# A change to a kernel

A Trainium2 kernel in raw Bass. Each change is traced through the code before it is run; then its result is given, and at the end why.

## The kernel

This version passes the check below. Parts that the changes do not touch are left out, as marked.

~~~python
import concourse.bass as bass
from concourse import mybir
from contextlib import ExitStack
F32 = mybir.dt.float32
BF16 = mybir.dt.bfloat16
I32 = mybir.dt.int32
ALU = mybir.AluOpType
ACT = mybir.ActivationFunctionType
P = 128
def sweep(eng, count, unroll, stages, reach=2, until=None):
    def static_step(s):
        for lag, stage in stages:
            if 0 <= s - lag < count:
                stage(s - lag, (s - lag) % unroll, (s - lag) // unroll)
    turns = (count - 1) // unroll
    first = -(-(max(lag for lag, _ in stages) + reach) // unroll)
    for s in range(first * unroll):
        static_step(s)
    with eng.Fori(first, turns) as i:
        for u in range(unroll):
            for lag, stage in stages:
                stage(i * unroll + (u - lag), (u - lag) % unroll, i if u >= lag else i - 1)
    for s in range(turns * unroll, until or count + max(lag for lag, _ in stages)):
        static_step(s)
def straight(count, stages):
    for s in range(count + max(lag for lag, _ in stages)):
        for lag, stage in stages:
            if 0 <= s - lag < count:
                stage(s - lag)
def apart(eng):
    eng.nop(nofuse=True)
def later(item, n):
    return not isinstance(item, int) or item >= n
def gnn_kernel(nc, x_in, src_in, dst_in, ea_in, rule_in, w0_in, bias_in, beta_in, w1_in, a_in, out):
    N, D = x_in.shape
    E = src_in.shape[0]
    PH = rule_in.shape[0]
    DB = D // PH
    HD = a_in.shape[0] // 2
    H = D // HD
    GB = 4
    GE = GB * P
    RING = 8
    NG = -(-E // (GE * RING)) * RING
    NB = NG * GB
    CT = -(-NB // P)
    FULL = E // P
    NT = -(-N // P)
    LAST = N - (NT - 1) * P
    NBAT = -(-NT // GB)
    TW = D + 2 * H
# ... lines 52 to 55 left out
    WIN = GE
    HALF = RING // 2
    OFF = 512
    WXB = 4
# ... lines 60 to 65 stand in the diff
        def sb(name, shape, dt=F32):
            return ctx.enter_context(nc.sbuf_tensor(name, shape, dt))
        def sem(name):
            return ctx.enter_context(nc.semaphore(name))
# ... lines 70 to 77 stand in the diff
        iota_f = sb("iota_f", [P, P])
        group_pick = sb("group_pick", [P, P])
        head_mask = sb("head_mask", [P, H])
        head_spread = sb("head_spread", [H, D])
# ... lines 82 to 87 stand in the diff
        phm_neg = sb("phm_neg", [P, D])
        spare = sb("spare", [1, 1])
        rule_rep = sb("rule_rep", [P, PH, PH])
# ... lines 91 to 97 left out
        flag_b = sb("flag_b", [P, CT, P], BF16)
        blk_f = sb("blk_f", [P, CT, 3])
        blk_pair = sb("blk_pair", [P, 2, CT])
        blk_i = sb("blk_i", [2 * CT, P], I32)
        blk_row = sb("blk_row", [1, 2, CT * P], I32)
        packed = sb("packed", [1, CT * P // GB], I32)
# ... lines 104 to 125 stand in the diff
        acc = sb("acc", [P, 2, N + WIN])
        h_rows = acc[:, 0, 0:NBAT * GE].rearrange("p (b t d) -> p b t d", b=NBAT, d=D)
# ... lines 128 to 134 stand in the diff
        scale = sb("scale", [P, RING])
        carried = sb("carried", [P, 2])
# ... lines 137 to 143 stand in the diff
        logit_v = sb("logit_v", [P, GB * H])
        logit = sb("logit", [P, WGT, GB * H])
        logit_d = sb("logit_d", [P, 2, GB * H])
        dst_i, src_i = (over(b).bitcast(I32) for b in (pos, fin))
        down, around = over(elu_e)[:, 0, :], over(elu_e)[:, 1, :]
        dst_f, src_f, start_f = (over(b) for b in (aggT, hT, seg_max))
        sums = ctx.enter_context(nc.psum_tensor("sums", [P, 2, 2, WIN], F32))
        shift_psum = sums[:, 1, 0, :]
        wgt_psum = sums[:, 1, 1, :]
        head_wgt = sums[:, 1, 0, 0:GB * H]
        head_run = sums[0:H, 1, 1, :]
# ... lines 155 to 160 stand in the diff
        prev_psum = bank[3][:, GE - 2 * CT:GE - CT]
        LDX = 7
        const_ready = sem("const_ready")
# ... lines 164 to 167 left out
        shifts_made = sem("shifts_made")
        weights_in = sem("weights_in")
        x_loaded = sems("x_loaded", LDX)
# ... lines 171 to 177 stand in the diff
        src_out = sem("src_out")
        key_T = sem("key_T")
# ... lines 180 to 210 left out
        mid_hT_psum = sem("mid_hT_psum")
        mid_hT = sem("mid_hT")
# ... lines 213 to 219 stand in the diff
        fin_neg = sem("fin_neg")
        fin_exp = sem("fin_exp")
# ... lines 222 to 225 left out
        out_stored = sems("out_stored", 4)
        def layer_sems(k):
# ... lines 228 to 235 stand in the diff
                headed=sem(f"headed{k}"),
                added=sem(f"added{k}"),
# ... lines 238 to 242 left out
                onehots=sem(f"onehots{k}"),
                onehotsT=sem(f"onehotsT{k}"),
                spread=sem(f"spread{k}"),
                targets=sem(f"targets{k}"),
                logits=sem(f"logits{k}"),
# ... lines 248 to 253 left out
        L0, L1 = layer_sems(0), layer_sems(1)
        TABLE_BANKS = ((0, GB), (GB, CT))
        W_DMA = 3 + 2 * PH + H
        self_res = sem("self_res")
        packed_ready = sem("packed_ready")
        def sweep_edges(eng, stages, until=None):
            sweep(eng, NG, RING, stages, reach=RING, until=until)
# ... lines 261 to 297 left out
        def offsets(eng, g):
            word = eng.value_load(packed[0:1, bass.ds(g, 1)], min_val=0, max_val=(WIN - P) * (1 + OFF + OFF * OFF))
            parts = (word % OFF, word // OFF % OFF, word // (OFF * OFF))
            return [0] + [nc.s_assert_within(eng.snap(x), 0, WIN - P, skip_runtime_bounds_check_because=
                                             "9 bits each, made by a min with WIN - P") for x in parts]
        @block.sync
        def _(sp):
# ... lines 305 to 350 left out
            def load_lists(g, s, use, k):
# ... lines 352 to 363 left out
                sp.dma_start(meta_g[:, half, :], meta[:, bass.ds(g, HALF), :]).then_inc(k["listed"][s // HALF], 16)
            def load_flags(g, s, k, rows):
                if later(g, RING):
                    sp.wait_ge(k["dropped"], g - (RING - HALF))
                    apart(sp)
                run = flag_dram[bass.ds(g * GE, HALF * GE + 1)].rearrange("(a e) -> a e", a=1)
                sp.dma_start(flags[0:rows, s // HALF, :], run.to_broadcast([rows, HALF * GE + 1])
                             ).then_inc(k["flagged"][s // HALF], 16)
# ... lines 372 to 377 left out
            def load_rows(g, s, use):
                if later(g, RING):
                    sp.wait_ge(L0["multiplied"], g - (RING - 1))
                if isinstance(g, int) and (g + 1) * GE > E:
                    whole = (E - g * GE) // P
                    rest = E - g * GE - whole * P
# ... lines 384 to 387 left out
                    if rest > 0:
                        sp.dma_start(msg[0:rest, s, whole, 0:D], ea_in[E - rest:E, :]).then_inc(L0["loaded"][s], 16)
                else:
                    sp.dma_start(msg[:, s, :, 0:D],
                                 ea_in[bass.ds(g * GE, GE), :].rearrange("(b p) d -> p b d", p=P)
                                 ).then_inc(L0["loaded"][s], 16)
            def flags0(g, s, use):
                if s % HALF == 0:
# ... lines 396 to 403 stand in the diff
            sp.dma_start(flag_dram[ct * P * P:NB * P + P].rearrange("(c e) -> c e", e=P),
# ... lines 405 to 411 stand in the diff
            sp.dma_start(meta_g[:, 0:HALF, GB:2 * GB], meta[:, 0:HALF, GB:2 * GB]).then_inc(first_keys, 16)
            sp.wait_ge(flags_stored, 32)
# ... lines 414 to 419 stand in the diff
            load_lists(0, 0, 0, L1)
            def store_wx(b, u, use):
                sp.wait_ge(mid_wx, b + 1)
                if isinstance(b, int) and b == NBAT - 1:
                    sp.dma_start(wx_dram[b * GE:N, :], msg[0:LAST, u, 0, :]).then_inc(wx_stored[u], 16)
                else:
# ... lines 426 to 444 stand in the diff
            sweep_edges(sp, [(0, load1), (2, flags1)])
            def store_out(b):
                t, r = extent(b)
                sp.wait_ge(fin_out, b + 1)
                if t == 1:
                    sp.dma_start(out[b * GE:N, :], res[0:r, b % FIN, 0:D]).then_inc(out_stored[b % FIN], 16)
# ... lines 451 to 456 left out
        def loads0(g):
            if (g + 1) * GE <= E:
                return 1
            left = max(E - g * GE, 0)
            return (left >= P) + (left % P > 0)
        @block.gpsimd
        def _(pool):
            pool.memset(dst_i[:, CT - 1, :], NOWHERE).then_inc(pads_in, 1)
            pool.memset(src_i[:, CT - 1, :], 0).then_inc(pads_in, 1)
            pool.memset(over(elu_e)[:, 0:2, :], 0.0).then_inc(shifts_made, 1)
            pool.memset(ident[:, :], 0.0).then_inc(self_pool, 1)
# ... lines 468 to 472 left out
            pool.affine_select(out=ident[:, :], in_=ident[:, :], pattern=[[-1, P]], compare_op=ALU.not_equal,
                               fill=1.0, base=0, channel_multiplier=1).then_inc(self_pool, 1)
            pool.affine_select(out=group_pick[:, :].rearrange("p (g b) -> p g b", b=GB),
                               in_=group_pick[:, :].rearrange("p (g b) -> p g b", b=GB),
                               pattern=[[-GB, P // GB], [0, GB]], compare_op=ALU.not_equal,
                               fill=1.0, base=0, channel_multiplier=1).then_inc(self_pool, 1)
            pool.affine_select(out=head_pick[:, :], in_=head_pick[:, :], pattern=[[-HD, H]], compare_op=ALU.not_equal,
                               fill=1.0, base=0, channel_multiplier=1).then_inc(self_pool, 1)
            pool.affine_select(out=head_mask[:, :], in_=head_mask[:, :], pattern=[[-HD, H]], compare_op=ALU.is_ge,
                               fill=0.0, base=0, channel_multiplier=1).then_inc(self_pool, 1)
            pool.affine_select(out=head_spread[:, :], in_=head_spread[:, :], pattern=[[1, D]], compare_op=ALU.is_ge,
                               fill=0.0, base=0, channel_multiplier=-HD).then_inc(self_pool, 1)
            pool.wait_ge(shifts_made, 1)
            pool.affine_select(out=down, in_=down, pattern=[[-1, P]], compare_op=ALU.not_equal,
                               fill=1.0, base=1, channel_multiplier=1).then_inc(shifts_made, 1)
            pool.affine_select(out=around, in_=around, pattern=[[P, P]], compare_op=ALU.not_equal,
                               fill=1.0, base=1 - P, channel_multiplier=1).then_inc(shifts_made, 1)
            pool.wait_ge(self_pool, 10)
            pool.affine_select(out=head_mask[:, :], in_=head_mask[:, :], pattern=[[HD, H]], compare_op=ALU.is_ge,
                               fill=0.0, base=HD - 1, channel_multiplier=-1).then_inc(self_pool, 1)
# ... lines 493 to 504 stand in the diff
                wait_row_batch(pool, b)
                tiles = nodes[:, b * GB:(b + 1) * GB, :]
                pool.tensor_tensor(tiles, tiles, h_rows[:, b, :, :], ALU.add).then_inc(pool_sum, 1)
            pool.wait_ge(h_stored, 16 * NBAT)
            def gather0(g, s, use):
                if isinstance(g, int) and g < HALF:
# ... lines 511 to 516 stand in the diff
                    pool.wait_ge(L0["listed"][1], 16 * (use + 1))
                if later(g, HRING):
                    pool.wait_ge(L0["lifted"], g - (HRING - 1))
                apart(pool)
                for b in range(GB):
                    n = real_rows(g, b)
                    if n:
                        pool.indirect_dma_start(hg[0:n, s % HRING, b, :], None, h_dram,
                                                bass.IndirectOffsetOnAxis(ap=meta_g[0:n, s, b:b + 1], axis=0)
                                                ).then_inc(L0["gathered"][s % HRING], 16)
# ... lines 527 to 530 left out
            pool.wait_ge(L0["dropped"], NG)
# ... lines 532 to 535 left out
            def near0(b):
                w = LAST if b == NBAT - 1 else GE
                seed = logs(b)[:, 0:w]
                pool.wait_ge(mid_seed, b + 1)
                if b >= 2:
                    pool.wait_ge(mid_lifted, b - 1)
                pool.tensor_tensor(diff[:, b % 2, 0:w], acc[:, 1, b * GE:b * GE + w], seed, ALU.mult).then_inc(mid_near, 1)
# ... lines 543 to 548 stand in the diff
                    pool.wait_ge(L1["multiplied"], g - (RING - 1))
                apart(pool)
                for b in range(GB):
                    n = real_rows(g, b)
                    if n:
                        pool.indirect_dma_start(msg[0:n, s, b, :], None, wx_dram,
                                                bass.IndirectOffsetOnAxis(ap=meta_g[0:n, s, b:b + 1], axis=0)
                                                ).then_inc(L1["gathered"][s], 16)
            for u in range(WXB):
                pool.wait_ge(wx_stored[u], 16 * ((NBAT - 1 - u) // WXB + 1))
            sweep_edges(pool, [(0, gather1)])
            def residual_sum(b):
                t, r = extent(b)
                tiles = above[0:r, b % FIN, 0:t * D]
                if b in POOL_RELU:
# ... lines 564 to 566 left out
                    pool.tensor_scalar(tiles, ring_h[0:r, b % HRING, 0:t * D], 0.0, None, ALU.max).then_inc(fin_cut, 1)
# ... lines 568 to 574 left out
        def _(act):
# ... lines 576 to 579 left out
            def load_list(flat, tile, done):
                act.dma_start(tile[:, 0:ct, :], flat[0:ct * P * P].rearrange("(t c e) -> c t e", c=P, e=P)).then_inc(done, 16)
                act.dma_start(tile[0:tail, ct, :], rows(flat, ct * P * P, tail)).then_inc(done, 16)
# ... lines 583 to 706 left out
            def h1(b):
                if b >= 2:
                    act.wait_ge(mid_hT_psum, b - 1)
                for t in range(1 if b == NBAT - 1 else GB):
                    n = b * GB + t
                    ins = act.activation(hn[:, b % 2, t, :], nodes[:, n, :], ACT.Relu,
                                         bias=norm[:, 1, n:n + 1], scale=norm[:, 0, n:n + 1])
                ins.then_inc(mid_h, 1)
            straight(NBAT, [(0, h1)])
            def weigh1(g, s, use):
# ... lines 717 to 720 left out
                if later(g, WGT):
                    act.wait_ge(L1["summed"], g - (WGT - 1))
                act.activation(wgt[:, s % WGT, :, :].rearrange("p b (h d) -> p (b h) d", h=H),
                               logit_d[:, s % 2, :].rearrange("p (k a) -> p k a", a=1).to_broadcast([P, GB * H, HD]),
# ... lines 725 to 734 stand in the diff
            last(weigh1, 2)
            last(merge1, 4)
# ... lines 737 to 756 left out
        def _(dve):
            dve.memset(nodes[:, NT - 1, :], 0.0).then_inc(node_pad, 1)
            links = [0]
            def link(ins):
                links[0] += 1
                ins.then_inc(setup_dve, 1)
# ... lines 763 to 804 left out
            for k, b in enumerate(BY_DVE):
                line = diff[:, k % 2, :]
                for i in range(GB):
                    n = b * GB + i
                    ins = dve.tensor_scalar(line[:, i * D:(i + 1) * D], nodes[:, n, :],
                                            norm[:, 0, n:n + 1], norm[:, 1, n:n + 1], ALU.mult, ALU.add)
                ins.then_inc(h_line, 1)
# ... lines 812 to 815 left out
            dve.tensor_copy(dst_f[:, :, :], dst_i[:, :, :]).then_inc(dst_rows, 1)
# ... lines 817 to 819 left out
            link(dve.tensor_tensor(start_f[:, :, 0], dst_f[:, :, 0], prev_psum, ALU.not_equal))
            dve.tensor_scalar(flag_b[:, :, :], start_f[:, :, :], -BIG, None, ALU.mult).then_inc(flags_made, 1)
            link(dve.tensor_tensor(blk_f[:, :, 0], dst_f[:, :, 0], bank[3][:, GE - CT:GE], ALU.subtract))
            link(dve.tensor_copy(blk_f[:, :, 1], bank[3][:, GE - CT:GE]))
            link(dve.tensor_scalar(blk_pair[:, 0, :], blk_f[:, :, 0], 0.0, float(WIN - P), ALU.max, ALU.min))
# ... lines 825 to 831 stand in the diff
                t, r = extent(b)
                wait_row_batch(dve, b)
# ... lines 834 to 840 left out
            dve.tensor_tensor(packed[:, :], part[:, :], off_b[:, :, 1], ALU.bitwise_or).then_inc(packed_ready, 1)
            dve.wait_ge(weights_in, 16 * W_DMA)
            for n in range(PH):
                left = rule_rep[:, n, :].rearrange("p (j a) -> p j a", a=1).to_broadcast([P, PH, DB])
# ... lines 845 to 850 left out
            dve.tensor_scalar(beta_ident[:, :], ident[:, :], beta[:, 0:1], None, ALU.mult).then_inc(beta_ready, 1)
            for j in range(2):
                ins = dve.tensor_scalar(a_heads[:, j * H:(j + 1) * H], head_mask[:, :], a_col[:, j:j + 1], None, ALU.mult)
            ins.then_inc(a_made, 1)
            dve.wait_ge(aug_psum, 1)
            dve.tensor_copy(w1_aug[:, 0:D], bank[0][:, 0:D])
            dve.tensor_copy(w1_aug[:, D:TW], bank[0][:, D:TW]).then_inc(aug_ready, 1)
            def one_hot(g, s, use, k):
                if later(g, RING):
                    dve.wait_ge(k["summed"], g - (RING - 1))
                dve.wait_ge(k["listed"][s // HALF], 16 * (use + 1))
# ... lines 862 to 921 left out
                dve.tensor_tensor(onehot[:, s, :, :], steps, key, ALU.is_equal).then_inc(L0["onehots"], 1)
# ... lines 923 to 941 left out
            def quotient0(b):
# ... lines 943 to 946 left out
                dve.scalar_tensor_tensor(rows, bank[b % HRING][:, 0:w], 2.0, rows, ALU.subtract, ALU.mult).then_inc(mid_agg, 1)
# ... lines 948 to 961 left out
            def hT1(b, u, use):
                dve.wait_ge(mid_hT_psum, b + 1)
                if later(b, 2):
                    dve.wait_ge(mid_wx_psum, b - 1)
                w = P if isinstance(b, int) and b == NBAT - 1 else GE
                dve.tensor_copy(hT[:, u % 2, 0:w], bank[u % 2][:, 0:w]).then_inc(mid_hT, 1)
            def wx1(b, u, use):
# ... lines 969 to 989 stand in the diff
                                         ).then_inc(L1["logits"], 1)
            def maxima1(g, s, use):
                dve.wait_ge(L1["msgT"], g + 1)
                segment_max(g, s, use, L1, H, bank[2][0:H, :])
            def shift1(g, s, use):
# ... lines 995 to 999 left out
            def products1(g, s, use):
                if later(g, 2):
                    dve.wait_ge(L1["summed"], g - 1)
                dve.wait_ge(L1["headed"], g + 1)
                head = head_wgt.rearrange("p (b h a) -> p b h a", h=H, a=1).to_broadcast([P, GB, H, HD])
# ... lines 1005 to 1011 stand in the diff
            last(logits1, 0)
            last(products1, 2)
            last(shift1, 1)
            last(maxima1, 0)
            last(products1, 1)
            last(shift1, 0)
            last(products1, 0)
            def divide(b):
# ... lines 1020 to 1025 left out
                if b >= HRING:
                    dve.wait_ge(fin_exp, b - HRING + 1)
                    dve.wait_ge(fin_sum, b - HRING + 1)
# ... lines 1029 to 1043 left out
        def _(pe):
# ... lines 1045 to 1053 left out
            pe.wait_ge(dst_rows, 1)
            pe.wait_ge(shifts_made, 3)
# ... lines 1056 to 1062 stand in the diff
            pe.wait_ge(src_out, len(TABLE_BANKS))
            pe.wait_ge(weights_in, 16 * W_DMA)
            pe.wait_ge(a_made, 1)
            pe.transpose(bank[0][:, 0:D], w1[:, :], ident[:, :])
            pe.matmul(bank[0][:, D:TW], w1[:, :], a_heads[:, :], start=True, stop=True).then_inc(aug_psum, 1)
            pe.wait_ge(aug_ready, 1)
            pe.wait_ge(packed_ready, 1)
            for par in range(1):
                for j in range(2):
                    ins = pe.matmul(sums[:, par, j, :], zero_row[0:1, 0:P], zero_row[0:1, :], start=True, stop=True)
            def segment_sums(g, s, k, where=own_sums, free=0):
                par = s % 2
                offset = offsets(pe, g)
                pe.wait_ge(k["onehots"], g + 1)
# ... lines 1077 to 1086 left out
                ins.then_inc(k["summed"], 1)
            def turn0(g, s, use):
# ... lines 1089 to 1094 left out
                ins.then_inc(L0["msgT"], 1)
# ... lines 1096 to 1114 left out
            pe.wait_ge(L0["added"], NG)
# ... lines 1116 to 1122 left out
            def layer_out(b):
# ... lines 1124 to 1128 left out
                for i in range(t):
                    part = logs(b)[:, 0:LAST] if last else logs(b)[:, i:GE:GB]
                    ins = pe.matmul(sums[0:rows, b % 2, 0, i * D:(i + 1) * D], part, phm_neg[:, :], start=True, stop=True)
                ins.then_inc(mid_out, 1)
            straight(NBAT, [(0, layer_out)])
            def turn_h(b, u, use):
# ... lines 1135 to 1137 left out
                for t in range(1 if isinstance(b, int) and b == NBAT - 1 else GB):
                    ins = pe.transpose(bank[u][:, t * P:(t + 1) * P], hn[:, u, t, :], ident[:, :])
                ins.then_inc(mid_hT_psum, 1)
            def layer_in(b, u, use):
                pe.wait_ge(mid_hT, b + 1)
                if later(b, 2):
                    pe.wait_ge(mid_wx, b - 1)
                elif isinstance(b, int) and b == 0:
                    pe.wait_ge(self_res, NBAT)
                for t in range(1 if isinstance(b, int) and b == NBAT - 1 else GB):
# ... lines 1148 to 1170 stand in the diff
                if later(g, 1):
                    pe.wait_ge(L1["scanned"], 2 * g - 1)
                for b in range(GB):
                    ins = pe.transpose(bank[2][0:H, b * P:(b + 1) * P], logit[:, s % WGT, b * H:(b + 1) * H], ident[:, :])
                ins.then_inc(L1["msgT"], 1)
            def unturn1(g, s, use):
# ... lines 1177 to 1179 left out
                if later(g, 1):
                    pe.wait_ge(L1["factored"], g)
                pe.matmul(bank[3][:, 64 + s:65 + s], head_spread[:, :], drop[0:H, s:s + 1], start=True, stop=True)
                for b in range(GB):
                    ins = pe.transpose(bank[3][:, b * H:(b + 1) * H], seg_max[0:H, s % 2, b * P:(b + 1) * P], ident[0:H, 0:H])
# ... lines 1185 to 1191 stand in the diff
            last(turn1, 0)
            pe.wait_ge(L1["spread"], NG)
            pe.wait_ge(L1["logits"], 2 * NG)
            last(sums1, 3, where=spare_sums, free=1)
            last(sums1, 2, free=1)
# ... lines 1197 to 1199 left out
            def turn_out(b):
                t, r = extent(b)
                if b >= HRING:
                    pe.wait_ge(fin_out, b - HRING + 1)
                for i in range(t):
                    pe.transpose(sums[0:r, b % 2, b // 2 % 2, i * D:(i + 1) * D], acc[:, 1, columns(b, i)], ident[:, :])
                    ins = pe.transpose(bank[b % HRING][0:r, i * D:(i + 1) * D], acc[:, 0, columns(b, i)], ident[:, :])
                ins.then_inc(fin_psum, 1)
            pe.wait_ge(L1["merged"], NG)
# ... lines 1209 to 1228 left out
~~~

## The check

Each version is built for the chip and then run in the instruction-level simulator with its race detector on. The run must end, and the outputs must be finite and agree with the reference within bounds. A version can fail by a data race, a semaphore race, a deadlock, NaN or inf, wrong values, a read of memory that it has not written, or a refusal by the build. The simulator fills memory that was never written with NaN and refuses most reads of bytes that still belong to an earlier tile.

## Change 1, to the kernel above

~~~diff
--- before.py
+++ after.py
@@ -60,6 +60,7 @@
     DVE_SLOTS = (1, 3)
     WGT = 4
     HRING = 4
+    PIECES = 3
     assert NT % GB == 1 and (NBAT - 1) % WXB == 0 and WGT == WXB and NG % RING == 0
     ctx = ExitStack()
     with ctx:
@@ -70,8 +71,9 @@
         def sems(name, n):
             return [sem(f"{name}{i}") for i in range(n)]
         h_dram = nc.dram_tensor("h_dram", [N, D], F32, kind="Internal").ap()
-        wx_dram = nc.dram_tensor("wx_dram", [N + WIN, TW], F32, kind="Internal").ap()
+        wx_dram = nc.dram_tensor("wx_dram", [N, TW], F32, kind="Internal").ap()
         flag_dram = nc.dram_tensor("flag_dram", [NB * P + P], BF16, kind="Internal").ap()
+        key_dram = nc.dram_tensor("key_dram", [NB * P], BF16, kind="Internal").ap()
         ident = sb("ident", [P, P])
         beta_ident = sb("beta_ident", [P, P])
         iota_i = sb("iota_i", [P, P], I32)
@@ -82,6 +84,8 @@
         head_pick = sb("head_pick", [P, H])
         neg_ident = sb("neg_ident", [P, P])
         junk = sb("junk", [1, 1])
+        place_i = sb("place_i", [P, 1], I32)
+        place = sb("place", [P, 1])
         zero_row = sb("zero_row", [1, WIN], BF16)
         beta = sb("beta", [P, 1])
         bias_all = sb("bias_all", [P, D])
@@ -104,22 +108,24 @@
         part = sb("part", [1, CT * P // GB], I32)
         meta = sb("meta", [P, CT * P // GB, 2 * GB], I32)
         nodes = sb("nodes", [P, NT, D])
-        hn = sb("hn", [P, 2, GB, D])
+        turn_rows = sb("turn_rows", [P, 4, GE])
+        hn = turn_rows[:, 0:2, :].rearrange("p u (t d) -> p u t d", t=GB)
         hn_row = hn[:, :, :, :].rearrange("p u t d -> p u (t d)")
-        hT = sb("hT", [P, 2, GE])
+        hT = turn_rows[:, 2:4, :]
+        key_rows = turn_rows[:, :, :].rearrange("p r e -> p (r e)").bitcast(BF16).rearrange("p (k e) -> p k e", k=2)
         stats = sb("stats", [P, NT, 6])
         mean_2 = sb("mean_2", [P, NT])
         spread_v = sb("spread_v", [P, NT])
         newton = sb("newton", [P, NT])
         norm = sb("norm", [P, 2, NT])
-        ring_h = sb("ring_h", [P, HRING, GE])
+        shared = sb("shared", [P, HRING + 6, GE])
+        ring_h = shared[:, 0:HRING, :]
         hg = ring_h[:, :, :].rearrange("p r (b d) -> p r b d", d=D)
         inv_head = sb("inv_head", [P, 2, GB * H])
         aggT = ring_h[:, 2:4, :]
+        node_logit = shared[0:PIECES * H, :, :].rearrange("p r e -> p (r e)").bitcast(BF16)[:, 0:N + WIN]
         FIN = 4
-        pos = sb("pos", [P, 2, GE])
-        elu_e = sb("elu_e", [P, 2, GE])
-        fin = sb("fin", [P, 2, GE])
+        pos, elu_e, fin = (shared[:, i:i + 2, :] for i in range(HRING, HRING + 6, 2))
         def over(buffer):
             flat = buffer[:, :, :] if len(buffer.shape) == 3 else buffer[:, :, :, :].rearrange("p a b c -> p a (b c)")
             return flat.rearrange("p a b -> p (a b)")[:, 0:CT * P].rearrange("p (t e) -> p t e", e=P)
@@ -128,7 +134,11 @@
         msg = sb("msg", [P, RING, GB, TW])
         meta_g = sb("meta_g", [P, RING, 2 * GB], I32)
         flags = sb("flags", [P, 2, HALF * GE + 1], BF16)
-        window = sb("window", [P, RING, GB, H])
+        ident_b = sb("ident_b", [P, P], BF16)
+        window = sb("window", [P, 2, GB, PIECES * H], BF16)
+        key_b = sb("key_b", [P, CT, P], BF16)
+        pieces = sb("pieces", [P, 2, GB, PIECES * H], BF16)
+        piece_rest = sb("piece_rest", [P, GB, H])
         seg_max = sb("seg_max", [P, 2, GE])
         diff = sb("diff", [P, 2, GE])
         drop = sb("drop", [P, RING])
@@ -137,7 +147,7 @@
         wgt = sb("wgt", [P, WGT, GB, D])
         prod = sb("prod", [P, 2, GB, D])
         onehot = sb("onehot", [P, RING, GB, P])
-        onehotT = sb("onehotT", [P, 2, GE])
+        onehotT = sb("onehotT", [P, 2, GE], BF16)
         log_rows = msg[:, :, :, :].rearrange("p r b t -> p (r b t)")
         res = onehot[:, 0:FIN, :, :].rearrange("p s b d -> p s (b d)")
         above = wgt[:, :, :, :].rearrange("p s b d -> p s (b d)")
@@ -155,6 +165,8 @@
         banks = ctx.enter_context(nc.psum_tensor("banks", [P, 4, GE], F32))
         bank = [banks[:, i, :] for i in range(4)]
         row_psum = bank[2]
+        window_psum = bank[0][:, 0:GB * PIECES * H]
+        target_psum = bank[1][:, 0:GB * H]
         own_sums = sums[:, 0, :, :]
         spare_sums0, spare_sums = banks[:, 2:4, :], banks[:, 0:2, :]
         iota_psum = bank[3][:, 0:P]
@@ -171,7 +183,9 @@
         node_pad = sem("node_pad")
         setup_dve = sem("setup_dve")
         base_found = sem("base_found")
-        key_rows = sem("key_rows")
+        keys_made = sem("keys_made")
+        key_flat = sem("key_flat")
+        keys_stored = sem("keys_stored")
         dst_rows = sem("dst_rows")
         src_rows = sem("src_rows")
         src_T = sem("src_T")
@@ -213,7 +227,11 @@
         mid_wx_psum = sem("mid_wx_psum")
         mid_wx = sem("mid_wx")
         wx_stored = sems("wx_stored", WXB)
-        pads_stored = sem("pads_stored")
+        pads_made = sem("pads_made")
+        piece_made = sem("piece_made")
+        pieces_made = sem("pieces_made")
+        pieces_psum = sem("pieces_psum")
+        pieces_kept = sem("pieces_kept")
         fin_psum = sem("fin_psum")
         fin_inv = sem("fin_inv")
         fin_y = sem("fin_y")
@@ -228,8 +246,9 @@
             return dict(
                 listed=sems(f"listed{k}_", 2),
                 flagged=sems(f"flagged{k}_", 2),
+                keyed=sems(f"keyed{k}_", 2 * k),
+                windowed=sem(f"windowed{k}"),
                 loaded=sems(f"loaded{k}_", (RING, 0)[k]),
-                windowed=sems(f"windowed{k}_", (0, RING)[k]),
                 gathered=sems(f"gathered{k}_", (HRING, RING)[k]),
                 msgT=sem(f"msgT{k}"),
                 lifted=sem(f"lifted{k}"),
@@ -396,8 +415,6 @@
                     load_flags(g, s, L0, P)
             sp.wait_ge(h_stored, 16 * NBAT)
             sp.wait_ge(const_ready, 1)
-            sp.dma_start(wx_dram[N:N + WIN, :].rearrange("(t p) d -> p t d", p=P), msg[:, 0, :, :]
-                         ).then_inc(pads_stored, 16)
             sp.wait_ge(flags_made, 1)
             sp.dma_start(flag_dram[0:ct * P * P].rearrange("(t c e) -> c t e", c=P, e=P), flag_b[:, 0:ct, :]
                          ).then_inc(flags_stored, 16)
@@ -405,7 +422,6 @@
                          flag_b[0:NB - ct * P + 1, ct, :]).then_inc(flags_stored, 16)
             sp.wait_ge(blk_made, 1)
             sp.dma_start(blk_row[:, :, :].rearrange("a k (t c) -> a (k t) c", c=P), blk_i[:, :]).then_inc(blk_loaded, 16)
-            sp.wait_ge(pads_stored, 16)
             for g in range(2):
                 load_rows(g, g, 0)
             sp.wait_ge(key_out, len(TABLE_BANKS))
@@ -414,6 +430,11 @@
             for g in range(2, HALF):
                 load_rows(g, g, 0)
             sweep_edges(sp, [(0, load0), (1, flags0)])
+            sp.wait_ge(key_flat, 1)
+            sp.dma_start(key_dram[0:ct * P * P].rearrange("(t c e) -> c t e", c=P, e=P), key_b[:, 0:ct, :]
+                         ).then_inc(keys_stored, 16)
+            sp.dma_start(key_dram[ct * P * P:NB * P].rearrange("(c e) -> c e", e=P), key_b[0:NB - ct * P, ct, :]
+                         ).then_inc(keys_stored, 16)
             sp.wait_ge(L0["onehots"], NG)
             for q in range(HRING):
                 sp.wait_ge(L0["gathered"][q], 64 * (NG // HRING - 1) + gather_signals(NG - HRING + q))
@@ -426,19 +447,18 @@
                     sp.dma_start(wx_dram[bass.ds(b * GE, GE), :].rearrange("(p t) d -> p (t d)", t=GB),
                                  msg[:, u, :, :].rearrange("p t d -> p (t d)")).then_inc(wx_stored[u], 16)
             sweep(sp, NBAT, WXB, [(0, store_wx)])
-            sp.wait_ge(packed_ready, 1)
+            sp.wait_ge(keys_stored, 32)
+            sp.wait_ge(mid_wx, NBAT)
             def load1(g, s, use):
-                if s % HALF == 0 and later(g, 1):
+                if s % HALF:
+                    return
+                if later(g, 1):
                     load_lists(g, s, use, L1)
-                if isinstance(g, int) and g == 0:
-                    for u in range(WXB):
-                        sp.wait_ge(wx_stored[u], 16 * ((NBAT - 1 - u) // WXB + 1))
                 if later(g, RING):
-                    sp.wait_ge(L1["targets"], g - (RING - 1))
-                first = sp.value_load(blk_row[0:1, 1, bass.ds(g * GB, 1)], min_val=0, max_val=N - 1)
-                offset = offsets(sp, g)
-                for b in range(GB):
-                    sp.dma_start(window[:, s, b, :], wx_dram[bass.ds(first + offset[b], P), D + H:TW]).then_inc(L1["windowed"][s], 16)
+                    sp.wait_ge(L1["onehotsT"], g - (RING - HALF))
+                    apart(sp)
+                run = key_dram[bass.ds(g * GE, HALF * GE)].rearrange("(a e) -> a e", a=1)
+                sp.dma_start(key_rows[:, s // HALF, :], run.to_broadcast([P, HALF * GE])).then_inc(L1["keyed"][s // HALF], 16)
             def flags1(g, s, use):
                 if s % HALF == 0:
                     load_flags(g, s, L1, H)
@@ -493,12 +513,15 @@
             pool.affine_select(out=head_spread[:, :], in_=head_spread[:, :], pattern=[[-1, D]], compare_op=ALU.is_ge,
                                fill=0.0, base=HD - 1, channel_multiplier=HD).then_inc(self_pool, 1)
             pool.iota(iota_i[:, :], pattern=[[1, P]], base=0, channel_multiplier=0).then_inc(self_pool, 1)
-            pool.wait_ge(self_pool, 13)
+            pool.iota(place_i[:, :], pattern=[[1, 1]], base=0, channel_multiplier=1).then_inc(self_pool, 1)
+            pool.wait_ge(self_pool, 14)
+            pool.tensor_copy(place[:, :], place_i[:, :]).then_inc(self_pool, 1)
+            pool.tensor_copy(ident_b[:, :], ident[:, :]).then_inc(self_pool, 1)
             pool.tensor_copy(iota_f[:, :], iota_i[:, :]).then_inc(self_pool, 1)
             pool.memset(spare[:, :], 1.0).then_inc(self_pool, 1)
             pool.memset(zero_row[:, :], 0.0).then_inc(self_pool, 1)
             pool.memset(msg[:, :, :, :], 0.0).then_inc(self_pool, 1)
-            pool.wait_ge(self_pool, 17)
+            pool.wait_ge(self_pool, 20)
             pool.memset(junk[:, :], 0.0).then_inc(const_ready, 1)
             pool.wait_ge(h_dve, len(BY_DVE))
             for b in POOL_SUMS:
@@ -511,6 +534,7 @@
                     pool.wait_ge(first_src, 16)
                     if g == 2:
                         pool.wait_ge(key_out, len(TABLE_BANKS))
+                        pool.wait_ge(key_flat, 1)
                 elif s < HALF:
                     pool.wait_ge(L0["listed"][0], 16 * use)
                 else:
@@ -543,6 +567,26 @@
                 pool.wait_ge(mid_near, b + 1)
                 pool.tensor_tensor(seed, acc[:, 0, b * GE:b * GE + w], seed, ALU.mult).then_inc(mid_quot, 1)
             straight(NBAT, [(0, near0)])
+            pool.memset(node_logit[:, N:N + WIN], 0.0).then_inc(pads_made, 1)
+            def split_logits(b, u, use):
+                t = 1 if isinstance(b, int) and b == NBAT - 1 else GB
+                logits = msg[:, u, 0:t, D + H:TW]
+                rest = piece_rest[:, 0:t, :]
+                pool.wait_ge(mid_wx, b + 1)
+                if later(b, 2):
+                    pool.wait_ge(pieces_psum, b - 1)
+                step = 2 * (PIECES - 1) * b
+                for i in range(PIECES):
+                    piece = pieces[:, u % 2, 0:t, i * H:(i + 1) * H]
+                    left = logits if i == 0 else rest
+                    ins = pool.tensor_copy(piece, left)
+                    if i < PIECES - 1:
+                        ins.then_inc(piece_made, 1)
+                        pool.wait_ge(piece_made, step + 2 * i + 1)
+                        pool.tensor_tensor(rest, left, piece, ALU.subtract).then_inc(piece_made, 1)
+                        pool.wait_ge(piece_made, step + 2 * i + 2)
+                ins.then_inc(pieces_made, 1)
+            straight(NBAT, [(0, lambda b: split_logits(b, b % WXB, b // WXB))])
             def gather1(g, s, use):
                 pool.wait_ge(L1["listed"][s // HALF], 16 * (use + 1))
                 if later(g, RING):
@@ -725,10 +769,11 @@
                                ACT.Exp).then_inc(L1["weighed"], 1)
                 act.activation(scale[:, s:s + 1], bank[3][:, 64 + s:65 + s], ACT.Exp).then_inc(L1["factored"], 1)
             def spread1(g, s, use):
-                act.wait_ge(L1["onehotsT"], g + 1)
+                act.wait_ge(L1["windowed"], g + 1)
                 if later(g, 2):
                     act.wait_ge(L1["targets"], g - 1)
-                act.activation(onehotT[:, s % 2, :], bank[0][:, :], ACT.Copy).then_inc(L1["spread"], 1)
+                act.activation(window[:, s % 2, :, :].rearrange("p b k -> p (b k)"), window_psum, ACT.Copy
+                               ).then_inc(L1["spread"], 1)
             def merge1(g, s, use, where=own_sums):
                 merge(g, s, use, L1, mid_agg, where)
             sweep_edges(act, [(5, weigh1), (1, spread1), (7, merge1)], until=NG + 2)
@@ -825,7 +870,9 @@
             link(dve.tensor_tensor(blk_pair[:, 1, :], blk_pair[:, 0, :], blk_f[:, :, 1], ALU.add))
             dve.tensor_tensor(dst_f[:, :, :], dst_f[:, :, :],
                               blk_pair[:, 1, :].rearrange("p (t a) -> p t a", a=1).to_broadcast([P, CT, P]), ALU.subtract
-                              ).then_inc(key_rows, 1)
+                              ).then_inc(keys_made, 1)
+            dve.wait_ge(keys_made, 1)
+            dve.tensor_copy(key_b[:, :, :], dst_f[:, :, :]).then_inc(key_flat, 1)
             dve.wait_ge(blk_T, 1)
             dve.tensor_copy(blk_i[:, :], sums[0:2 * CT, 1, 0, 0:P]).then_inc(blk_made, 1)
             for b in DVE_SUMS:
@@ -969,21 +1016,38 @@
                 dve.wait_ge(mid_wx_psum, b + 1)
                 if later(b, WXB):
                     dve.wait_ge(wx_stored[u], 16 * use)
+                    apart(dve)
+                    dve.wait_ge(pieces_made, b - (WXB - 1))
                 if not (isinstance(b, int) and b == NBAT - 1):
                     dve.tensor_copy(msg[:, u, IN_BANK, :], sums[:, u % 2, 1, 0:TW])
                 t = 1 if isinstance(b, int) and b == NBAT - 1 else IN_BANK
                 dve.tensor_copy(msg[:, u, 0:t, :], bank[2 + u % 2][:, 0:t * TW].rearrange("p (t d) -> p t d", d=TW)
                                 ).then_inc(mid_wx, 1)
-            sweep(dve, NBAT, WXB, [(1, hT1), (3, wx1)])
+            def keep_logits(b, u, use):
+                dve.wait_ge(pieces_psum, b + 1)
+                if isinstance(b, int) and b == NBAT - 1:
+                    dve.tensor_copy(node_logit[:, b * GE:N], sums[0:PIECES * H, u % 2, 0, 0:LAST]).then_inc(pieces_kept, 1)
+                else:
+                    dve.tensor_copy(node_logit[:, bass.ds(b * GE, GE)].rearrange("h (p t) -> h t p", t=GB),
+                                    sums[0:PIECES * H, u % 2, 0, :].rearrange("h (t p) -> h t p", t=GB)
+                                    ).then_inc(pieces_kept, 1)
+            sweep(dve, NBAT, WXB, [(1, hT1), (5, keep_logits), (3, wx1)])
             def one_hot1(g, s, use):
                 one_hot(g, s, use, L1)
+            def one_hotT1(g, s, use):
+                dve.wait_ge(L1["keyed"][s // HALF], 16 * (use + 1))
+                if later(g, 2):
+                    dve.wait_ge(L1["targets"], g - 1)
+                lo = s % HALF * GE
+                dve.tensor_scalar(onehotT[:, s % 2, :], key_rows[:, s // HALF, lo:lo + GE], place[:, 0:1], None, ALU.is_equal
+                                  ).then_inc(L1["onehotsT"], 1)
             def logits1(g, s, use):
                 dve.wait_ge(L1["gathered"][s], 64 * use + gather_signals(g))
                 dve.wait_ge(L1["targets"], g + 1)
                 if later(g, 1):
                     dve.wait_ge(L1["logits"], 2 * g)
                 dve.tensor_tensor(logit_v[:, :].rearrange("p (b h) -> p b h", h=H),
-                                  bank[1][:, 0:GB * H].rearrange("p (b h) -> p b h", h=H),
+                                  target_psum.rearrange("p (b h) -> p b h", h=H),
                                   msg[:, s, :, D:D + H], ALU.add).then_inc(L1["logits"], 1)
                 dve.wait_ge(L1["logits"], 2 * g + 1)
                 dve.scalar_tensor_tensor(logit[:, s % WGT, :], logit_v[:, :], 0.2, logit_v[:, :], ALU.mult, ALU.max
@@ -1005,7 +1069,7 @@
                 dve.tensor_tensor(prod[:, s % 2, :, :].rearrange("p b (h d) -> p b h d", h=H), head,
                                   msg[:, s, :, 0:D].rearrange("p b (h d) -> p b h d", h=H), ALU.mult
                                   ).then_inc(L1["multiplied"], 1)
-            sweep_edges(dve, [(6, products1), (3, logits1), (5, shift1), (4, maxima1), (0, one_hot1)], until=NG + 2)
+            sweep_edges(dve, [(6, products1), (3, logits1), (5, shift1), (4, maxima1), (1, one_hotT1), (0, one_hot1)], until=NG + 2)
             last(products1, 3)
             last(shift1, 2)
             last(maxima1, 1)
@@ -1056,7 +1120,7 @@
             pe.matmul(prev_psum, down, dst_f[:, :, P - 1], start=True, stop=False, skip_group_check=True)
             pe.matmul(prev_psum[:, 1:CT], around, dst_f[:, 0:CT - 1, P - 1], start=False, stop=True, skip_group_check=True)
             pe.matmul(bank[3][:, GE - CT:GE], group_pick[:, :], dst_f[:, :, 0], start=True, stop=True).then_inc(base_found, 1)
-            pe.wait_ge(key_rows, 1)
+            pe.wait_ge(keys_made, 1)
             pe.transpose(sums[0:2 * CT, 1, 0, 0:P], blk_pair[:, :, :].rearrange("p k t -> p (k t)"), ident[:, :]
                          ).then_inc(blk_T, 1)
             turn_table(dst_f, 2, key_T)
@@ -1148,23 +1212,37 @@
                     where = sums[:, u, 1, 0:TW] if t == IN_BANK else bank[2 + u][:, t * TW:(t + 1) * TW]
                     ins = pe.matmul(where, hT[:, u, t * P:(t + 1) * P], w1_aug[:, :], start=True, stop=True)
                 ins.then_inc(mid_wx_psum, 1)
-            sweep(pe, NBAT, 2, [(1, turn_h), (2, layer_in)])
+            def turn_logits(b, u, use):
+                pe.wait_ge(pieces_made, b + 1)
+                if later(b, 2):
+                    pe.wait_ge(pieces_kept, b - 1)
+                for t in range(1 if isinstance(b, int) and b == NBAT - 1 else GB):
+                    ins = pe.matmul(sums[0:PIECES * H, u, 0, t * P:(t + 1) * P], pieces[:, u, t, :], ident_b[:, :],
+                                    start=True, stop=True)
+                ins.then_inc(pieces_psum, 1)
+            sweep(pe, NBAT, 2, [(1, turn_h), (5, turn_logits), (2, layer_in)])
             pe.wait_ge(mid_wx, NBAT)
-            def onehotT1(g, s, use):
-                pe.wait_ge(L1["onehots"], g + 1)
+            pe.wait_ge(pieces_kept, NBAT)
+            pe.wait_ge(pads_made, 1)
+            def windows1(g, s, use):
+                node = pe.value_load(blk_row[0:1, 1, bass.ds(g * GB, 1)], min_val=0, max_val=N - 1)
+                offset = offsets(pe, g)
                 if later(g, 1):
                     pe.wait_ge(L1["spread"], g)
                 for b in range(GB):
-                    ins = pe.transpose(bank[0][:, b * P:(b + 1) * P], onehot[:, s, b, :], ident[:, :])
-                ins.then_inc(L1["onehotsT"], 1)
+                    ins = pe.matmul(window_psum[:, b * PIECES * H:(b + 1) * PIECES * H],
+                                    node_logit[:, bass.ds(node + offset[b], P)], ident_b[0:PIECES * H, 0:PIECES * H],
+                                    start=True, stop=True)
+                ins.then_inc(L1["windowed"], 1)
             def targets1(g, s, use):
                 pe.wait_ge(L1["spread"], g + 1)
-                pe.wait_ge(L1["windowed"][s], 16 * GB * (use + 1))
+                pe.wait_ge(L1["onehotsT"], g + 1)
                 if later(g, 1):
                     pe.wait_ge(L1["logits"], 2 * g - 1)
                 for b in range(GB):
-                    ins = pe.matmul(bank[1][:, b * H:(b + 1) * H], onehotT[:, s % 2, b * P:(b + 1) * P], window[:, s, b, :],
-                                    start=True, stop=True)
+                    for i in range(PIECES):
+                        ins = pe.matmul(target_psum[:, b * H:(b + 1) * H], onehotT[:, s % 2, b * P:(b + 1) * P],
+                                        window[:, s % 2, b, i * H:(i + 1) * H], start=(i == 0), stop=(i == PIECES - 1))
                 ins.then_inc(L1["targets"], 1)
             def turn1(g, s, use):
                 pe.wait_ge(L1["logits"], 2 * g + 2)
@@ -1185,7 +1263,7 @@
                 ins.then_inc(L1["unturned"], 1)
             def sums1(g, s, use, where=own_sums, free=0):
                 segment_sums(g, s, L1, where, free)
-            sweep_edges(pe, [(4, turn1), (1, onehotT1), (7, sums1), (2, targets1), (4, unturn1)], until=NG + 2)
+            sweep_edges(pe, [(4, turn1), (1, windows1), (7, sums1), (2, targets1), (4, unturn1)], until=NG + 2)
             last(turn1, 1)
             last(sums1, 4)
             last(unturn1, 1)
~~~

### Trace

1. Hunks in order.
 - PIECES=3. `wx_dram` shrinks to N rows, and `key_dram` is added.
 - `place_i` and `place` are new. `hn` and `hT` become slices of `turn_rows`, which `key_rows` also views as bf16.
 - `ring_h`, `pos`, `elu_e` and `fin` become slices of `shared`, which `node_logit` also views as bf16.
 - `ident_b`, `key_b`, `pieces` and `piece_rest` are new. `window` has two bf16 slots and `onehotT` is bf16.
 - `window_psum` is in bank 0 and `target_psum` in bank 1.
 - Semaphores: `key_rows` becomes `keys_made`; `key_flat`, `keys_stored`, `pads_made`, `piece_made`, `pieces_made`, `pieces_psum`, `pieces_kept`, `keyed` and a scalar `windowed` are added.
 - SP: the pad store is dropped, keys are stored, and `load1` loads key rows by halves.
 - Pool: extra constants, a `key_flat` wait, the pad memset and `split_logits`.
 - ACT: `spread1` copies windows.
 - DVE: `key_b`, an extra wait in `wx1`, `keep_logits` and `one_hotT1`.
 - PE: `turn_logits`, `windows1`, and three-piece `targets1`.

2. Do the views fit? `turn_rows` holds 4*512*4 = 8192 bytes, 4096 bf16, so `key_rows` is [P,2,2048], and HALF*GE = 2048. `shared` holds 10*2048 = 20480 bytes, 10240 bf16. `node_logit` needs N+512 of them. N is not printed, but a larger N would already strain `acc`. `over()` of a three-dimensional slice still gives [P,CT,P].

3. Space: `window` goes from 512 to 192 bytes and `onehotT` from 4096 to 2048. `key_b` adds CT*256, where `over()` limits CT to 8, so at most 2048. `pieces` adds 192, `piece_rest` 64, `ident_b` 256 and place 8. Net growth is about 200 bytes at most. The total cannot be formed.

4. Pool constants: the wait was 13; one more iota makes 14. Then `place`, `ident_b`, `iota_f`, `spare`, `zero_row` and `msg` make 20, and `pool.wait_ge(self_pool, 20)` matches. `ident_b` reads `ident` after 14.

5. Key table. `dst_f` is `aggT`, ring slots 2 and 3. Could gather0 overwrite it before `key_b` is made? Groups 0 and 1 write slots 0 and 1; g==2 waits `key_flat`. The DVE copy waits `keys_made` first, so the read after write on DVE has its semaphore. Keys in the window are 0..127, exact in bf16. Larger integers round to values at or above 256, never into 0..127. The layout `(t c e)` agrees with block t*P+c. `NB - ct*P` partitions cover the last table, as the flag store does with one more.

6. Key rows against `hn`/`hT`. SP issues the first load after `mid_wx >= NBAT` and `keys_stored >= 32`. The last `wx1` waits for the last `layer_in`, which comes after every `turn_h` and `hT1`. So those bytes are free. At g=8 the load waits `onehotsT >= 4`: groups 0..3 are read, exactly half 0. At g=12 it waits 8: groups 4..7. `keyed[half]` is 16*(use+1), and the next load of a half is issued only after the consumers' instructions on that half finished, so no count mixes.

7. `split_logits` counts: four `piece_made` per b. b=0 waits 1,2,3,4; b=1 starts at step=4 and waits 5..8. Each read of `rest` or a piece follows a completed writer. Is `piece_rest` overwritten at b+1 while the last copy of b reads it? No: at b+1 the subtract that rewrites `rest` comes after the wait for `piece_made` on that batch's first copy, a later Pool instruction than the last copy of b, so the wait covers that copy too. `pieces[u % 2]` is reused after `pieces_psum >= b-1`, which means b-2 was read. `msg[u]` is rewritten at b after `pieces_made >= b-3`, so b-4 is done.

8. Middle sweeps. DVE: lags 1,5,3, unroll 4, first = ceil(7/4)=2; it was ceil(5/4)=2, unchanged. PE: unroll 2, first grows from 2 to ceil(7/2)=4. Is turns still above 4? The passing DVE sweep needs (NBAT-1)//4 >= 3, so NBAT >= 13 and PE turns >= 6. No step is issued twice. In the loop the lowest b of lag 5 is 8-5=3, so `later(b,2)` is right. The last static block starts at NBAT-1, so the integer test for the last batch still works.

9. Deadlock in that ring? PE step s: turn_h(s-1), turn_logits(s-5), layer_in(s-2). turn_logits(s-5) needs Pool's split, which needs wx1(s-5) at DVE step s-2. Ahead of that stand hT1(s-3), fed by PE step s-2, and keep(s-7), fed by turn_logits(s-7) at PE step s-2. PE waits only on its own earlier steps. It runs out at both ends.

10. PSUM of `turn_logits`: `sums[0:12, u, 0, ...]`. `layer_out` used this bank, but layer_in(0) waits `self_res >= NBAT` and precedes turn_logits(0) on PE. Its reuse waits `pieces_kept >= b-1`. `wx` sits in `sums[:, u, 1]`, another bank. Each column block is a lone start matmul, so clearing bits loses nothing. L1 uses `sums` after `pieces_kept >= NBAT`. How `segment_sums` opens its accumulation is left out, but `layer_out` already dirtied these banks with no reset printed after it.

11. Layout of `keep_logits`: output column t*P+p; destination `"h (p t) -> h t p"` puts it at p*4+t, the same node order as the `wx_dram` store. The last batch uses one tile with columns 0:LAST to N. With the pad memset, 0..N+WIN is fully written. DVE writes bf16 to SBUF, which is legal; PSUM is only read as fp32.

12. Does `node_logit` overwrite live data? In the printed code `ring_h` is last used in L0 by gathers, and `keep_logits` comes after norm of layer 0's output, hence after `added` NG. The pad memset on Pool follows `dropped` NG and near0; it falls at byte 2N. With N above 4096 (step 8) that is byte 8192 or later, past `ring_h`, in pos/elu_e/fin, whose printed early uses are tables. Their other uses are left out. Final-stage writes follow `fin_psum`, issued after `merged` NG.

13. `windows1`: out = node_logit[12,128].T @ identity 12x12, giving [128,12]. Highest column is N-1+384+127 = N+510, inside N+512. `blk_row` is ready: PE waited `packed_ready`, though the lines making `packed` from it are partly left out. Bank 0 is reused after `spread >= g`; the ACT copy into `window[s%2]` waits `targets >= g-1`. The window values are exact bf16 pieces.

14. `targets1`: three matmuls per b, start on i=0. The next b's start clears the bank's bits but keeps the data of closed groups, as the Trainium skill's PSUM page says. Partition j of `onehotT` is key==j through `place`, the transpose of `onehot`. Both operands are bf16. Three rounded pieces carry about 24 bits.

15. L1 ring: targets(g) at PE step g+2 needs one_hotT1(g) at DVE step g+1. DVE step g+1 waits at most logits(g-2) on targets(g-2), PE step g, and one_hotT1(g) waits for targets(g-2) too. Static steps to NG+1 include one_hotT1(NG-1) at NG and targets1(NG-1) at NG+1. No cycle.

16. Removed waits: the `wx_stored` waits left SP, but Pool repeats them before gather1. The `pads_stored` waits left with their store. `wx_dram` is only gathered by source index now, inside N.

17. Forecast: nothing found fails. The riskiest new access is `node_logit` over `shared`, closed for its readers by `pe.wait_ge(pieces_kept, NBAT)` and `pads_made`; the remaining doubt lies in unseen uses of those slices. The version is expected to pass.

Verdict before the run: it passes the check (chance of passing: 77 in 100).

### Result

The version passed the check. It also gave the right result on a Trainium2 chip.

## Why change 1 passed

A near version failed with a data race:

~~~text
PsumBankConflict: PSUM bank conflict (core 0): Activation READ(banks) and the earlier PE WRITE(banks) both use PSUM bank 5, partitions 0-31, and nothing orders them: the earlier instruction is PE instruction #3775 and engine Activation is only synchronized with PE instructions through #3771.
Prior Instruction I-10097 :  PE Matmult out=[dt.float32@banks_set+588:[[2048, 128], [1, 4]]] in=[dt.float32@onehotT_set+524:[[1056, 128], [1, 4]], dt.float32@onehotT_set+384:[[1056, 128], [1, 128]]] start_tensor_calc=True stop_tensor_calc=True tile_size=(128, 128) tile_position=(0, 0)  update:S[targets1]++1
[cut]
~~~

From that version to this one (the hunks that bear on the fault; 14 others are left out):

~~~diff
--- before.py
+++ after.py
@@ -131,6 +136,6 @@
         flags = sb("flags", [P, 2, HALF * GE + 1], BF16)
         ident_b = sb("ident_b", [P, P], BF16)
-        piece_sum = sb("piece_sum", [PIECES * H, H])
-        piece_sum_b = sb("piece_sum_b", [PIECES * H, H], BF16)
+        window = sb("window", [P, 2, GB, PIECES * H], BF16)
+        key_b = sb("key_b", [P, CT, P], BF16)
         pieces = sb("pieces", [P, 2, GB, PIECES * H], BF16)
         piece_rest = sb("piece_rest", [P, GB, H])
@@ -143,5 +148,5 @@
         prod = sb("prod", [P, 2, GB, D])
         onehot = sb("onehot", [P, RING, GB, P])
-        onehotT = sb("onehotT", [P, 2, GE + GB * H])
+        onehotT = sb("onehotT", [P, 2, GE], BF16)
         log_rows = msg[:, :, :, :].rearrange("p r b t -> p (r b t)")
         res = onehot[:, 0:FIN, :, :].rearrange("p s b d -> p s (b d)")
@@ -161,6 +166,6 @@
         bank = [banks[:, i, :] for i in range(4)]
         row_psum = bank[2]
-        turned_psum = banks[:, 0:2, :].rearrange("p a e -> p (a e)")[:, 0:GE + GB * H]
-        target_psum = bank[1][:, 64:64 + GB * H]
+        window_psum = bank[0][:, 0:GB * PIECES * H]
+        target_psum = bank[1][:, 0:GB * H]
         own_sums = sums[:, 0, :, :]
         spare_sums0, spare_sums = banks[:, 2:4, :], banks[:, 0:2, :]
@@ -750,8 +770,9 @@
                 act.activation(scale[:, s:s + 1], bank[3][:, 64 + s:65 + s], ACT.Exp).then_inc(L1["factored"], 1)
             def spread1(g, s, use):
-                act.wait_ge(L1["onehotsT"], g + 1)
+                act.wait_ge(L1["windowed"], g + 1)
                 if later(g, 2):
                     act.wait_ge(L1["targets"], g - 1)
-                act.activation(onehotT[:, s % 2, :], turned_psum, ACT.Copy).then_inc(L1["spread"], 1)
+                act.activation(window[:, s % 2, :, :].rearrange("p b k -> p (b k)"), window_psum, ACT.Copy
+                               ).then_inc(L1["spread"], 1)
             def merge1(g, s, use, where=own_sums):
                 merge(g, s, use, L1, mid_agg, where)
@@ -1195,23 +1225,23 @@
             pe.wait_ge(pieces_kept, NBAT)
             pe.wait_ge(pads_made, 1)
-            def onehotT1(g, s, use):
+            def windows1(g, s, use):
                 node = pe.value_load(blk_row[0:1, 1, bass.ds(g * GB, 1)], min_val=0, max_val=N - 1)
                 offset = offsets(pe, g)
-                pe.wait_ge(L1["onehots"], g + 1)
                 if later(g, 1):
                     pe.wait_ge(L1["spread"], g)
                 for b in range(GB):
-                    pe.transpose(bank[0][:, b * P:(b + 1) * P], onehot[:, s, b, :], ident[:, :])
-                for b in range(GB):
-                    ins = pe.matmul(bank[1][:, b * H:(b + 1) * H], node_logit[:, bass.ds(node + offset[b], P)],
-                                    piece_sum_b[:, :], start=True, stop=True)
-                ins.then_inc(L1["onehotsT"], 1)
+                    ins = pe.matmul(window_psum[:, b * PIECES * H:(b + 1) * PIECES * H],
+                                    node_logit[:, bass.ds(node + offset[b], P)], ident_b[0:PIECES * H, 0:PIECES * H],
+                                    start=True, stop=True)
+                ins.then_inc(L1["windowed"], 1)
             def targets1(g, s, use):
                 pe.wait_ge(L1["spread"], g + 1)
+                pe.wait_ge(L1["onehotsT"], g + 1)
                 if later(g, 1):
                     pe.wait_ge(L1["logits"], 2 * g - 1)
                 for b in range(GB):
-                    ins = pe.matmul(target_psum[:, b * H:(b + 1) * H], onehotT[:, s % 2, b * P:(b + 1) * P],
-                                    onehotT[:, s % 2, GE + b * H:GE + (b + 1) * H], start=True, stop=True)
+                    for i in range(PIECES):
+                        ins = pe.matmul(target_psum[:, b * H:(b + 1) * H], onehotT[:, s % 2, b * P:(b + 1) * P],
+                                        window[:, s % 2, b, i * H:(i + 1) * H], start=(i == 0), stop=(i == PIECES - 1))
                 ins.then_inc(L1["targets"], 1)
             def turn1(g, s, use):
~~~

The easiest place to break is the PSUM traffic between PE and ACT in layer 1. In one PE step `windows1(g)` is followed, after `sums1(g-6)` where there is one, by `targets1(g-1)`, whose only wait on ACT is `spread` >= g. `spread1(g)` waits for `windowed` >= g+1 and `targets` >= g-1, so nothing orders its PSUM read against `targets1(g-1)`.

The version holds because the two use different banks: `window_psum = bank[0][:, 0:GB * PIECES * H]` and `target_psum = bank[1][:, 0:GB * H]`. `spread1` reads only the first. Writes to bank 0 wait for `spread` >= g, and writes to bank 1 wait for `logits` >= 2g-1.

The near version had the same order, but ACT copied `turned_psum`, which runs from bank 0 into bank 1, while the targets went to column 64 onward of bank 1. The message's `banks_set+588` is 512+64+12, the fourth block of `target_psum` at H = 4, with `update:S[targets1]`. PE #3775 is four past #3771, the number of target matmuls, so ACT was likely synchronised only through the last matmul of `onehotT1`. The columns were disjoint. The rule, from the message and the PSUM page, goes by bank and quadrant. The ACT instruction is cut from the message; `spread1` is likely.

The trace in hindsight. The forecast was right. Steps 13 and 14 come nearest: step 13 closes reuse of bank 0, but no step sets ACT's read of bank 0 beside the unordered target writes to bank 1, the risk the near run exposes.

Step 15 is false: "DVE step g+1 waits at most logits(g-2) on targets(g-2), PE step g". `maxima1(g-3)` stands in that step ahead of `one_hotT1(g)` and waits for `msgT` from `turn1(g-3)`, PE step g+1. That is still before step g+2, so no cycle follows.

A sentence of step 5 is also false: "Larger integers round to values at or above 256". The integers 128 to 255 are exact in bf16 and stay as they are; only those from 256 up land at or above 256. None of them becomes a value in 0..127, so the step's conclusion stands.

Steps 10, 12 and 13 leaned partly on left-out lines: how `segment_sums` accumulates, other uses of the `shared` slices, and how `packed` is made. The pass shows no fault there in the tested run; the chip gave the right result too.

To carry over. When a change moves PSUM results between banks or widens a copy out of PSUM, list the banks each engine's access covers and check every pair of engines that no wait orders; disjoint columns of one bank are not enough.
